# A change to a kernel

A Trainium2 kernel in raw Bass. Each change is traced through the code before it is run; then its result is given, and at the end why.

## The inputs

The reference program's inputs, by name, type and shape:

~~~text
x: float32 [4, 512, 512]
ctx_1024: float32 [4, 512, 256]
L0_attn_w_atten: float32 [1536, 512]
L0_attn_w_proj: float32 [512, 512]
L0_xattn_Wq: float32 [128, 256]
L0_xattn_bq: float32 [128]
L0_xattn_Wk: float32 [128, 256]
L0_xattn_bk: float32 [128]
L0_ffn_W_router: float32 [512, 8]
L0_ffn_We_gate: float32 [8, 512, 352]
L0_ffn_We_up: float32 [8, 512, 352]
L0_ffn_We_down: float32 [8, 352, 512]
L0_ffn_Ws_gate: float32 [512, 704]
L0_ffn_Ws_up: float32 [512, 704]
L0_ffn_Ws_down: float32 [704, 512]
~~~

## The kernel

This version passes the check below. Parts that the changes do not touch are left out, as marked.

~~~python
from contextlib import ExitStack
import numpy as np
import concourse.bass as bass
from concourse import mybir
P = 128
F32 = mybir.dt.float32
F32R = mybir.dt.float32r
I32 = mybir.dt.int32
ALU = mybir.AluOpType
ACT = mybir.ActivationFunctionType
AX_X = mybir.AxisListType.X
BATCHES, TOKENS, DIM = 4, 512, 512
CTX = 256
HEADS, HDIM = 16, 32
EXPERTS, EDIM = 8, 352
SHARED = 2
SLOTS = EXPERTS + SHARED
TT = TOKENS // P
TILES = BATCHES * TT
CC = DIM // P
GROUPS = HEADS * HDIM // P
GH = P // HDIM
STEPS = GROUPS * TT
LEAST = 2
ROUTED_TILES = 2 * TILES + 2 * (EXPERTS - 2)
SLOT_COLS = ROUTED_TILES + 2
GU_SIZE, D_SIZE = SLOTS * 2 * DIM * EDIM, SLOTS * EDIM * DIM
EXP_LAG, DIVIDE_LAG, TURN_LAG, WEIGH_LAG = 1, 2, 3, 4
HCHUNKS = [(f * P, min(P, EDIM - f * P)) for f in range((EDIM + P - 1) // P)]
NF = len(HCHUNKS)
EPS = 1e-5
SCALE = float(HDIM) ** -0.5
MASKED = -1e30
LOWEST = -3e38
def build(nc, x, ctxT, waT, wpT, wqT, wkT, bq, bk, wr, we, cosT, sinT, out):
    with ExitStack() as stack:
        def sb(name, shape, dt=F32):
            return stack.enter_context(nc.sbuf_tensor(name, shape, dt))
        def sem(name):
            return stack.enter_context(nc.semaphore(name))
        acc = sb("acc", [P, TILES, DIM])
        ident = sb("ident", [P, P])
# ... lines 43 to 46 left out
        xn3_d = nc.dram_tensor("xn3_d", [BATCHES * TOKENS, DIM], F32).ap()
        y_d = nc.dram_tensor("y_d", [ROUTED_TILES * P, DIM], F32).ap()
        attention = stack.enter_context(ExitStack())
        def sb(name, shape, dt=F32):
            return attention.enter_context(nc.sbuf_tensor(name, shape, dt))
# ... lines 52 to 60 left out
        v_sb = sb("v_sb", [P, TT, DIM])
        qs = sb("qs", [3 * HDIM, 2, GH, TOKENS], F32R)
        ks = sb("ks", [3 * HDIM, 2, GH, TOKENS], F32R)
        assert WEIGH_LAG == TT
        probs = [sb(f"probs{i}", [P, GH, (i + 1) * P]) for i in range(TT)]
        probsT = [sb(f"probsT{i}", [P, GH, (TT - 1 + i) * P]) for i in range(2)]
        mx = sb("mx", [P, 2, GH])
        nb = sb("nb", [P, 2, GH])
        sums = sb("sums", [P, 2, GH])
        rsum = sb("rsum", [P, 2, GH])
        ctx_sb = sb("ctx_sb", [P, CTX // P, TOKENS])
        wp_sb = sb("wp_sb", [P, CC, DIM])
        wq_sb = sb("wq_sb", [P, CTX // P, P])
        wk_sb = sb("wk_sb", [P, CTX // P, P])
        wr_sb = sb("wr_sb", [P, CC, EXPERTS])
        bias_sb = sb("bias_sb", [P, 2])
        iota8 = sb("iota8", [P, TT, EXPERTS])
        stats = sb("stats", [P, TT, 6])
        mv = sb("mv", [P, TT, 2])
# ... lines 80 to 83 left out
        yT = sb("yT", [P, GROUPS, TOKENS])
# ... lines 85 to 98 left out
        def sb(name, shape, dt=F32):
            return stack.enter_context(nc.sbuf_tensor(name, shape, dt))
# ... lines 101 to 131 left out
        G_BANK, U_BANK, HT_BANK, Y_BANK, COUNT_BANK = 0, 1, 2, 5, 7
# ... lines 133 to 144 left out
        both = sb("both", [P, TILES, EXPERTS])
        tots = sb("tots", [P, TILES, EXPERTS])
        before = sb("before", [P, TILES + 1, EXPERTS])
# ... lines 148 to 159 left out
        ps = stack.enter_context(nc.psum_tensor("ps", [P, 8, 512], F32))
        S_BANK, T_BANK, O_BANK, QK_BANK, X_BANK = 0, 2, 4, 5, 6
        PROJ_BANKS = (S_BANK, S_BANK + 1, X_BANK, X_BANK + 1)
        NEXT_BANK = QK_BANK
        V_BANKS = (O_BANK, T_BANK, T_BANK + 1, O_BANK)
        VALUES = {3 * t + at: (t, chunks) for t in range(TT) for at, chunks in enumerate(((0, 1), (2,), (3,)))}
        VALUE_COPIES = {3 * t + 3: t for t in range(TT)}
        QK_PLACES = {0: (0, (0, 1)), 1: (0, (2, 3)), 3: (1, (0, 1)), 4: (1, (2, 3))}
        ROPE_PLACES = {2: (0, (0,)), 4: (0, (1,)), 5: (1, (0,)), 7: (1, (1,))}
        CTX_QK = {1: 0, 2: 1}
        LN2_TURNS = {4: (0,), 5: (1,), 7: (2,), 8: (3,)}
        ENERGIES = {10: (0,), 11: (1,), 20: (2,), 21: (3,)}
        E_MAX, E_EXP, E_DIVIDE, E_TURN, E_COPY = 1, 2, 4, 5, 7
        MIXES = {28 + TT * t + c: (t, c) for t in range(TT) for c in range(TT)}
        MIX_ADDS = {28 + TT * t + TT: (t,) for t in range(TT)}
# ... lines 175 to 179 left out
        ROUTES = {56 + t: t for t in range(TT)}
        ROUTE, END_ROUTE = 64, 60
        CROSS_PLACES = END_ROUTE + 2
        NEXT_STATS = {22: (0, 1), 23: (2, 3)}
        NEXT_VARIANCE = 24
        NEXT_SCALES = {26: 0, 27: 1, 29: 2, 30: 3}
        NEXT_TURNS = {40: 0, 42: 1, 44: 2, 46: 3}
        NEXT_QK = 48
        PROJECTIONS = {64 + (GROUPS - 1) * t + g: (t, g) for t in range(TT) for g in range(GROUPS - 1)}
        SPLIT_PLACES = (56, 60, 64, 68, 72, 76)
        CONSTS, LANE_PART = 7, 4
        SHARED_PLACES = 1 + 3 * TILES
        NEXT_SPLIT = 15
        ROUTE_PLACE = CROSS_PLACES // 2 - 1
        BOTH_PLACE, COUNT_PLACE, SUM_PLACE, EXPERT_PLACE, SLOT_PLACE, LANE_PLACE = 33, 34, 35, 36, 37, 38
        TABLE_PLACE = LANE_PLACE + 2 * TILES // LANE_PART
        LAG = 2
        def shared_step(place):
            return divmod(place - 1, 3)
        def second_ln(b):
            return b * 3 - 1
        def next_ln(b):
            return 1 if isinstance(b, int) and b == 0 else b * 3
        def third_ln(b, last):
            return b * 3 if last else b * 3 + 1
        def route_place(p):
            return END_ROUTE if isinstance(p, int) and p == BATCHES - 1 else ROUTE
        END_LN = 3 * BATCHES - 2
        def queries_keys(place, b, last, table):
            group, at = divmod(place, STEPS)
            if at in table and group + 1 < GROUPS:
                yield (b, group + 1) + table[at]
            if place - NEXT_QK in table and not last:
                yield (b + 1, 0) + table[place - NEXT_QK]
        x_loaded = sem("x_loaded")
        wa_loaded = sem("wa_loaded")
        tables_loaded = sem("tables_loaded")
        w_loaded = sem("w_loaded")
# ... lines 218 to 229 left out
        qk_used = sem("qk_used")
        rope_link = sem("rope_link")
        rope_sine = sem("rope_sine")
        rope_done = sem("rope_done")
        stacked = sem("stacked")
        s_mm = sem("s_mm")
        s_masked = sem("s_masked")
        nb_done = sem("nb_done")
        exp_done = sem("exp_done")
        rsum_done = sem("rsum_done")
        p_ready = sem("p_ready")
        pT_mm = sem("pT_mm")
        pT_done = sem("pT_done")
        pv_mm = sem("pv_mm")
        yT_done = sem("yT_done")
        proj_mm = sem("proj_mm")
        proj_added = sem("proj_added")
        qk2_mm = sem("qk2_mm")
        qk2_done = sem("qk2_done")
        e_mm = sem("e_mm")
# ... lines 250 to 283 left out
        waited = sem("waited")
        def pass_wait(eng):
            eng.nop().then_inc(waited, 1)
        W_LOADS = 7
        STACK = 2 * 3 * GH * 16
        ROUTER_LINKS = 19
        ROPE_LINKS = 4
        def weight_chunks(gu, d):
            return ([gu[:, i:i + 2, :] for i in range(0, 2 * CC, 2)] +
                    [d[:, 0:NF - 1, :], d[0:HCHUNKS[-1][1], NF - 1, :]])
        WC = CC + 2
        RAW = 3 * 16
        def block_range(eng, e):
            lo = eng.value_load(first_i[0:1, bass.ds(e, 1)], min_val=0, max_val=ROUTED_TILES - LEAST)
            hi = eng.value_load(first_i[0:1, bass.ds(e + 1, 1)], min_val=LEAST, max_val=ROUTED_TILES)
            return lo, hi
# ... lines 300 to 303 left out
        NCTX = CTX // P
        block = stack.enter_context(nc.Block())
        @block.sync
        def _(sp):
            sp.dma_start(acc[:, 0:TT, :], x_v[0]).then_inc(x_loaded, 16)
            def load_context(p):
                sp.wait_ge(xn3_stored, p * 16 + 1)
                sp.dma_start(ctx_sb[:], ctx_v[:, bass.ds(p * NCTX, NCTX), :]).then_inc(ctx_loaded, 16)
            def stack_heads(b, g):
                for i, (stacks, parts) in enumerate(((qs, (rope_b, rope_b, rope_a)), (ks, (rope_b, rope_a, rope_b)))):
                    sp.wait_ge(rope_done, b * (2 * GROUPS) + (2 * g + i + 1))
                    for j, part in enumerate(parts):
                        for h in range(GH):
                            sp.dma_start(stacks[j * HDIM:(j + 1) * HDIM, g % 2, h, :].bitcast(F32),
                                         part[i][h * HDIM:(h + 1) * HDIM, :]).then_inc(stacked, 16)
            def store_xn3(p, ln):
                sp.wait_ge(ln_xn, ln * TT + TT)
                sp.dma_start(xn3_v[:, bass.ds(p * TT, TT), :], xn[:]).then_inc(xn3_stored, 16)
# ... lines 322 to 336 left out
            def load_weights(s):
                if not isinstance(s, int) or s:
                    sp.wait_ge(lo_made, s * WC)
                f0, fn = HCHUNKS[-1]
                sp.dma_start(gu_raw[:], gu_v[:, bass.ds(s * (2 * CC), 2 * CC), :]).then_inc(raw_loaded, 16)
                sp.dma_start(d_raw[:, 0:NF - 1, :], d_v[bass.ds(s * EDIM, (NF - 1) * P), :]
                             .rearrange("(f p) n -> p f n", p=P)).then_inc(raw_loaded, 16)
                sp.dma_start(d_raw[0:fn, NF - 1, :], d_v[bass.ds(s * EDIM + f0, fn), :]).then_inc(raw_loaded, 16)
            def beside(b, p, last=False):
                if p is not None:
                    load_context(p)
                for g in range(1, GROUPS):
                    stack_heads(b, g)
                if last:
                    load_weights(0)
                if p is not None:
                    store_xn3(p, third_ln(b, last))
                if not last:
                    stack_heads(b + 1, 0)
# ... lines 356 to 359 left out
            def load_tokens(j):
                t = j % TILES
                if j:
                    sp.wait_ge(shared.x_turned, j)
                sp.dma_start(shared.x[:], xn3_v[:, t, :]).then_inc(shared.x_loaded, 16)
            BEFORE_LAST = 9
# ... lines 366 to 377 left out
            def store_tiles(e):
                lo, hi = block_range(sp, e)
                with sp.Fori(lo, hi) as j:
                    sp.wait_ge(routed.y_out, j + 2)
                    sp.dma_start(y_d[bass.ds(j * P, P), :], y_sb[:]).then_inc(y_stored, 16)
# ... lines 383 to 405 left out
        def _(pool):
# ... lines 407 to 417 left out
            def root(ln):
                pool.wait_ge(ln_var, ln + 1)
                nc.gpsimd.tensor_tensor(rstd[:], veps[:], power[:], ALU.pow).then_inc(ln_rstd, 1)
            def rotate(b, g):
                for i in range(2):
                    e = b * (2 * GROUPS) + (2 * g + i)
                    low, high = rope_a[i], rope_b[i]
                    pool.wait_ge(rope_link, e * ROPE_LINKS + 1)
                    nc.gpsimd.tensor_tensor(low[:], low[:], sin_sb[:], ALU.mult).then_inc(rope_sine, 1)
                    pool.wait_ge(rope_link, e * ROPE_LINKS + 4)
                    nc.gpsimd.tensor_tensor(low[:].bitcast(F32R), low[:], high[:], ALU.subtract).then_inc(rope_done, 1)
            def beside(b, last=False):
                if not isinstance(b, int) or b:
                    root(second_ln(b))
                rotate(b, 1)
                rotate(b, 2)
                if not last:
                    root(next_ln(b))
                rotate(b, 3)
                if not isinstance(b, int) or b:
                    root(third_ln(b, last))
                if not last:
                    rotate(b + 1, 0)
# ... lines 441 to 466 left out
            def gather(j):
                nc.gpsimd.tensor_copy(table_cur[:], table[:, bass.ds(j, 1)]).then_inc(cur_copied, 1)
                pool.wait_ge(cur_copied, j + 1)
                pass_wait(pool)
                pool.indirect_dma_start(out=routed.x[:], out_offset=None, in_=xn3_d,
                                        in_offset=bass.IndirectOffsetOnAxis(ap=table_cur[:, 0:1], axis=0))\
                    .then_inc(routed.x_loaded, 16)
            gather(0)
            total = pool.value_load(first_i[0:1, EXPERTS:EXPERTS + 1], min_val=EXPERTS * LEAST, max_val=ROUTED_TILES)
            with pool.Fori(0, total) as j:
                pool.wait_ge(routed.x_turned, j + 1)
                pass_wait(pool)
                gather(j + 1)
            pool.wait_ge(y_all, 1)
# ... lines 481 to 488 left out
        def _(act):
            def copy_turned(dst, ln, tiles, banks=(X_BANK, X_BANK + 1)):
                for t in tiles:
                    act.wait_ge(ln_tr, ln * TT + t + 1)
                    nc.scalar.copy(dst[:, :, t * P:(t + 1) * P],
                                   ps[:, banks[t % 2], :].rearrange("p (c n) -> p c n", c=CC)).then_inc(ln_xnT, 1)
            def exponentials(b, n, h):
                w = (n % TT + 1) * P
                if h == 0:
                    act.wait_ge(nb_done, b * STEPS + n + 1)
                pr = probs[n % TT][:, h, 0:w]
                nc.scalar.activation(pr, pr, ACT.Exp, bias=nb[:, n % 2, h:h + 1], scale=SCALE,
                                     accum_out=sums[:, n % 2, h:h + 1]).then_inc(exp_done, 1)
            def copy_probsT(b, n, h):
                w = (n % TT + 1) * P
                if n >= 2 and h == 0:
                    act.wait_ge(pv_mm, b * STEPS + n - 1)
                act.wait_ge(pT_mm, b * HEADS * TT + GH * n + h + 1)
                nc.scalar.copy(probsT[n % 2][:, h, 0:w], ps[:, T_BANK + h % 2, 0:w]).then_inc(pT_done, 1)
            def copy_yT(b, n):
                if n % TT == TT - 1:
                    act.wait_ge(pv_mm, b * STEPS + n + 1)
                    nc.scalar.copy(yT[:, n // TT, :], ps[:, O_BANK, :]).then_inc(yT_done, 1)
            def cross(p, ln2, ln3, place):
                if place - 1 in CTX_QK:
                    i = CTX_QK[place - 1]
                    act.wait_ge(qk2_mm, p * 2 + i + 1)
                    nc.scalar.activation((q2, k2)[i][:], ps[:, X_BANK + i, :], ACT.Identity, bias=bias_sb[:, i:i + 1],
                                         scale=1.0).then_inc(qk2_done, 1)
                copy_turned(xn_xT, ln2, LN2_TURNS.get(place - 1, ()))
                for t in ENERGIES.get(place - E_EXP, ()):
                    act.wait_ge(e_nb, p * TT + t + 1)
                    nc.scalar.activation(att[:, t % 2, :], ps[:, X_BANK + t % 2, :], ACT.Exp, bias=a_nb[:, t:t + 1],
                                         scale=1.0, accum_out=a_sums[:, t:t + 1]).then_inc(e_exp, 1)
                for t in ENERGIES.get(place - E_COPY, ()):
                    act.wait_ge(aT_mm, p * TT + t + 1)
                    nc.scalar.copy(attT[:, :, t * P:(t + 1) * P],
                                   ps[:, X_BANK + t % 2, :].rearrange("p (c n) -> p c n", c=TT)).then_inc(aT_done, 1)
                copy_turned(xn_xT, ln3, LN3_TURNS.get(place - 1, ()))
                if place == route_place(p):
                    act.wait_ge(r_shift, p + 1)
                    nc.scalar.activation(r_sc[:], r_t[:], ACT.Exp).then_inc(r_exp, 1)
            def high_part(n, buf, i):
                src, dst = weight_chunks(gu_raw, d_raw)[i], weight_chunks(gu_hi[buf], d_hi[buf])[i]
                nc.scalar.copy(dst, src).then_inc(hi_made, 1)
            def copy_values(b, place):
                if place in VALUE_COPIES:
                    t = VALUE_COPIES[place]
                    act.wait_ge(v_mm, b * TT + t + 1)
                    nc.scalar.copy(v_sb[:, t, :], ps[:, V_BANKS[t], :]).then_inc(v_done, 1)
            def attend(b, p, last=False):
                if p is None:
                    for place in range(STEPS):
                        copy_values(b, place)
                for r in range(STEPS + WEIGH_LAG):
                    for h in range(GH):
                        if 0 <= r - EXP_LAG < STEPS:
                            exponentials(b, r - EXP_LAG, h)
                        if 0 <= r - TURN_LAG < STEPS:
                            copy_probsT(b, r - TURN_LAG, h)
                        place = GH * r + h
                        if p is not None:
                            copy_values(b, place)
                        if p is not None:
                            cross(p, second_ln(b), third_ln(b, last), place)
                        if place - 1 in NEXT_TURNS and not last:
                            act.wait_ge(qk_mm, b * (2 * GROUPS) + 2 * GROUPS)
                            copy_turned(xnT, next_ln(b), (NEXT_TURNS[place - 1],), (NEXT_BANK, NEXT_BANK))
                        if place in SPLIT_PLACES and last:
                            if place == SPLIT_PLACES[0]:
                                act.wait_ge(raw_loaded, RAW)
                                act.wait_ge(stacked, BATCHES * GROUPS * STACK)
                            high_part(0, 0, SPLIT_PLACES.index(place))
                    if 0 <= r - WEIGH_LAG < STEPS:
                        copy_yT(b, r - WEIGH_LAG)
            copy_turned(xnT, 0, range(TT))
            attend(0, None)
            act.wait_ge(w_loaded, 16 * W_LOADS)
            with act.Fori(1, BATCHES - 1) as b:
                attend(b, b - 1)
            attend(BATCHES - 1, BATCHES - 2, last=True)
            def split(n, buf):
                act.wait_ge(raw_loaded, n * RAW + RAW)
                for i in range(WC):
                    high_part(n, buf, i)
            def turn(path, j):
                act.wait_ge(path.x_turned, j + 1)
                nc.scalar.copy(path.xT_hi[:], ps[:, path.xT_bank, :].rearrange("p (c n) -> p c n", c=CC))\
                    .then_inc(path.xT_hi_done, 1)
            def silu(path, j):
                act.wait_ge(path.gu_mm, j + 1)
                nc.scalar.activation(sg[:], ps[:, G_BANK, 0:EDIM], ACT.Silu).then_inc(path.sg_done, 1)
            def hidden_high(path, j):
                act.wait_ge(path.hT_mm, j + 1)
                nc.scalar.copy(h_hi[:], ps[:, HT_BANK, 0:NF * P].rearrange("p (f n) -> p f n", f=NF))\
                    .then_inc(path.h_hi_done, 1)
            def put_routed(j):
                act.wait_ge(routed.y_mm, j + 1)
                act.wait_ge(y_stored, j * 16 + 16)
                nc.scalar.copy(y_sb[:], ps[:, Y_BANK, :]).then_inc(routed.y_out, 1)
            turn(shared, 0)
            for place in range(SHARED_PLACES):
# ... lines 591 to 598 left out
                if place - NEXT_SPLIT in range(WC):
                    if place == NEXT_SPLIT:
                        act.wait_ge(raw_loaded, 2 * RAW)
                    high_part(1, 1, place - NEXT_SPLIT)
            hidden_high(shared, TILES - 1)
            turn(routed, 0)
            act.wait_ge(slots_ready, 2)
            for e in range(EXPERTS):
                lo, hi = block_range(act, e)
# ... lines 608 to 614 left out
                if e == 0:
                    act.wait_ge(shared.y_mm, TILES)
                split(e + 2, e % 2)
                with act.Fori(lo + 1, hi) as j:
# ... lines 619 to 631 left out
        def _(pe):
            pe.wait_ge(consts, 3)
            def turn_tile(ln, t, src, bank):
                for c in range(CC):
                    last = nc.tensor.transpose(ps[:, bank, c * P:(c + 1) * P], src[:, t, c * P:(c + 1) * P], ident[:])
                last.then_inc(ln_tr, 1)
            def turn_ln(ln, tiles, src, free):
                for t in tiles:
                    pe.wait_ge(ln_xn, ln * TT + t + 1)
                    if t < 2:
                        pe.wait_ge(free[t][0], free[t][1])
                    else:
                        pe.wait_ge(ln_xnT, ln * TT + t - 1)
                    turn_tile(ln, t, src, X_BANK + t % 2)
            def turn_next(b, t):
                ln = next_ln(b)
                pe.wait_ge(ln_xn, ln * TT + t + 1)
                if t == 0:
                    pe.wait_ge(qk_used, b * (2 * GROUPS) + 2 * GROUPS)
                else:
                    pe.wait_ge(ln_xnT, ln * TT + t)
                turn_tile(ln, t, xn1, NEXT_BANK)
            def project_qk(b, g, i, chunks):
                e = 2 * g + i
                if chunks[0] == 0 and (not isinstance(b, int) or b or e):
                    pe.wait_ge(qk_used, b * (2 * GROUPS) + e)
                for c in chunks:
                    col = i * DIM + g * P
                    last = nc.tensor.matmul(ps[:, QK_BANK, :], wa_sb[:, c, col:col + P], xnT[:, c, :],
                                            start=(c == 0), stop=(c == CC - 1))
                if CC - 1 in chunks:
                    last.then_inc(qk_mm, 1)
            def scores(b, n, h):
                g, i = divmod(n, TT)
                w = max((i + 1) * P, 2 * P)
                if h == 0:
                    pe.wait_ge(stacked, b * (GROUPS * STACK) + (g + 1) * STACK)
                if n or h >= 2:
                    pe.wait_ge(s_masked, b * HEADS * TT + GH * n + h - 1)
                nc.tensor.matmul(ps[:, S_BANK + h % 2, 0:w], qs[:, g % 2, h, i * P:(i + 1) * P],
                                 ks[:, g % 2, h, 0:w],
                                 start=True, stop=True).then_inc(s_mm, 1)
            def turn_probs(b, n, h):
                pe.wait_ge(p_ready, b * HEADS * TT + GH * n + h + 1)
                if n or h >= 2:
                    pe.wait_ge(pT_done, b * HEADS * TT + GH * n + h - 1)
                for j in range(n % TT + 1):
                    last = nc.tensor.transpose(ps[:, T_BANK + h % 2, j * P:(j + 1) * P],
                                               probs[n % TT][:, h, j * P:(j + 1) * P], ident[:])
                last.then_inc(pT_mm, 1)
            def weigh(b, n, j):
                g, i = divmod(n, TT)
                if j == 0:
                    pe.wait_ge(pT_done, b * HEADS * TT + GH * n + GH)
                    if i == 0 and g >= 1:
                        pe.wait_ge(yT_done, b * GROUPS + g)
                for h in range(GH):
                    last = nc.tensor.matmul(ps[h * HDIM:(h + 1) * HDIM, O_BANK, i * P:(i + 1) * P],
                                            v_sb[:, j, g * P + h * HDIM:g * P + (h + 1) * HDIM],
                                            probsT[n % 2][:, h, j * P:(j + 1) * P],
                                            start=(j == 0), stop=(j == i), skip_group_check=True)
                if j == i:
                    last.then_inc(pv_mm, 1)
            def project_out(b, t, g):
                out_mm = nc.tensor.matmul(ps[:, PROJ_BANKS[t], :], yT[:, g, t * P:(t + 1) * P], wp_sb[:, g, :],
                                          start=(g == 0), stop=(g == GROUPS - 1))
                if g == GROUPS - 1:
                    out_mm.then_inc(proj_mm, 1)
            def project_last(p):
                pe.wait_ge(yT_done, p * GROUPS + GROUPS)
                for t in range(TT):
                    project_out(p, t, GROUPS - 1)
            def cross(p, ln2, ln3, place):
                if place in CTX_QK:
                    i = CTX_QK[place]
                    w = (wq_sb, wk_sb)[i]
                    pe.wait_ge(ctx_loaded, p * 16 + 16)
                    pe.wait_ge(proj_added, p * TT + TT)
                    for c in range(NCTX):
                        last = nc.tensor.matmul(ps[:, X_BANK + i, :], w[:, c, :], ctx_sb[:, c, :],
                                                start=(c == 0), stop=(c == NCTX - 1))
                    last.then_inc(qk2_mm, 1)
                turn_ln(ln2, LN2_TURNS.get(place, ()), xn, [(qk2_done, p * 2 + 1), (qk2_done, p * 2 + 2)])
                for t in ENERGIES.get(place, ()):
                    if t < 2:
                        pe.wait_ge(ln_xnT, ln2 * TT + TT)
                    else:
                        pe.wait_ge(aT_done, p * TT + t - 1)
                    nc.tensor.matmul(ps[:, X_BANK + t % 2, :], q2[:, t * P:(t + 1) * P], k2[:], start=True, stop=True)\
                        .then_inc(e_mm, 1)
                for t in ENERGIES.get(place - E_TURN, ()):
                    pe.wait_ge(a_ready, p * TT + t + 1)
                    for c in range(TT):
                        last = nc.tensor.transpose(ps[:, X_BANK + t % 2, c * P:(c + 1) * P],
                                                   att[:, t % 2, c * P:(c + 1) * P], ident[:])
                    last.then_inc(aT_mm, 1)
                if place in MIXES:
                    t, c = MIXES[place]
                    if c == 0 and t < 2:
                        pe.wait_ge(aT_done, p * TT + TT)
                    elif c == 0:
                        pe.wait_ge(xm_added, p * TT + t - 1)
                    mix = nc.tensor.matmul(ps[:, X_BANK + t % 2, :], xn_xT[:, c, t * P:(t + 1) * P], attT[:, c, :],
                                           start=(c == 0), stop=(c == TT - 1))
                    if c == TT - 1:
                        mix.then_inc(xm_mm, 1)
                turn_ln(ln3, LN3_TURNS.get(place, ()), xn, [(xm_added, p * TT + TT - 1), (xm_added, p * TT + TT)])
                if place in ROUTES:
                    t = ROUTES[place]
                    pe.wait_ge(ln_xnT, ln3 * TT + TT)
                    for c in range(CC):
                        last = nc.tensor.matmul(ps[:, X_BANK, t * EXPERTS:(t + 1) * EXPERTS],
                                                xn_xT[:, c, t * P:(t + 1) * P], wr_sb[:, c, :],
                                                start=(c == 0), stop=(c == CC - 1))
                    if t == TT - 1:
                        last.then_inc(r_mm, 1)
            def values(b, place):
                if place in VALUES:
                    t, chunks = VALUES[place]
                    if place == 3 * (TT - 1):
                        pe.wait_ge(v_done, b * TT + 1)
                    for c in chunks:
                        v = nc.tensor.matmul(ps[:, V_BANKS[t], :], xnT[:, c, t * P:(t + 1) * P],
                                             wa_sb[:, c, 2 * DIM:3 * DIM], start=(c == 0), stop=(c == CC - 1))
                    if CC - 1 in chunks:
                        v.then_inc(v_mm, 1)
            def attend(b, p, last=False):
                if p is None:
                    pe.wait_ge(ln_xnT, TT)
                else:
                    project_last(p)
                if p is None:
                    for place in range(STEPS):
                        values(b, place)
                for r in range(STEPS + WEIGH_LAG):
                    if r == 0 and p is not None:
                        pe.wait_ge(proj_added, p * TT + 2)
                    if r == TURN_LAG:
                        pe.wait_ge(v_done, b * TT + (TT - 1))
                    if r == WEIGH_LAG:
                        pe.wait_ge(v_done, b * TT + TT)
                    for h in range(GH):
                        if r < STEPS:
                            scores(b, r, h)
                        if 0 <= r - WEIGH_LAG < STEPS and h <= (r - WEIGH_LAG) % TT:
                            weigh(b, r - WEIGH_LAG, h)
                        if 0 <= r - TURN_LAG < STEPS:
                            turn_probs(b, r - TURN_LAG, h)
                        place = GH * r + h
                        if p is not None:
                            values(b, place)
                        if place in PROJECTIONS:
                            t, g = PROJECTIONS[place]
                            if g == 0 and t == 0:
                                if p is None:
                                    pe.wait_ge(w_loaded, 16 * W_LOADS)
                                pe.wait_ge(s_masked, b * (HEADS * TT) + HEADS * TT)
                                pe.wait_ge(yT_done, b * GROUPS + (GROUPS - 1))
                            if g == 0 and t == 2 and p is not None:
                                pe.wait_ge(r_shift, p + 1)
                                pe.wait_ge(ln_xnT, third_ln(b, last) * TT + TT)
                            project_out(b, t, g)
                        if place == NEXT_QK and not last:
                            pe.wait_ge(ln_xnT, next_ln(b) * TT + TT)
                        for what in queries_keys(place, b, last, QK_PLACES):
                            project_qk(*what)
                        if p is not None:
                            cross(p, second_ln(b), third_ln(b, last), place)
                        if place in NEXT_TURNS and not last:
                            turn_next(b, NEXT_TURNS[place])
# ... lines 802 to 812 left out
            def turn(path, j):
                pe.wait_ge(path.x_loaded, j * 16 + 16)
                for c in range(CC):
                    last = nc.tensor.transpose(ps[:, path.xT_bank, c * P:(c + 1) * P], path.x[:, c * P:(c + 1) * P], ident[:])
                last.then_inc(path.x_turned, 1)
            def gate_up(path, j, buf, chunks=range(CC)):
                if chunks[0] == 0:
                    pe.wait_ge(path.xT_done, j + 1)
                for c in chunks:
                    for i, (xT, w) in enumerate(((path.xT_hi, gu_hi[buf]), (path.xT_hi, gu_lo[buf]), (path.xT_lo, gu_hi[buf]))):
                        for m, bank in enumerate((G_BANK, U_BANK)):
                            last = nc.tensor.matmul(ps[:, bank, 0:EDIM], xT[:, c, :], w[:, m * CC + c, :],
                                                    start=(c == 0 and i == 0), stop=(c == CC - 1 and i == 2))
                if chunks[-1] == CC - 1:
                    last.then_inc(path.gu_mm, 1)
            def down(path, j, buf):
                pe.wait_ge(path.hT_done, j + 1)
                for f, (f0, fn) in enumerate(HCHUNKS):
                    for i, (h, w) in enumerate(((h_hi, d_hi[buf]), (h_hi, d_lo[buf]), (h_lo, d_hi[buf]))):
                        last = nc.tensor.matmul(ps[:, Y_BANK, :], h[0:fn, f, :], w[0:fn, f, :],
                                                start=(f == 0 and i == 0), stop=(f == NF - 1 and i == 2))
                last.then_inc(path.y_mm, 1)
            def turn_hidden(path, j):
                pe.wait_ge(path.h_done, j + 1)
                for f in range(NF):
                    last = nc.tensor.transpose(ps[:, HT_BANK, f * P:(f + 1) * P], hidden[:, f * P:(f + 1) * P], ident[:])
                last.then_inc(path.hT_mm, 1)
# ... lines 840 to 913 left out
        def _(dve):
# ... lines 915 to 917 left out
            def tile_stats(b, ln, t):
                nc.vector.bn_stats(stats[:, t, :], acc[:, bass.ds(b * TT + t, 1), :]
                                   .rearrange("p o d -> p (o d)")).then_inc(ln_stats, 1)
            def variances(ln):
                per = 2 * TT
                dve.wait_ge(ln_stats, ln * per + TT)
                pass_wait(dve)
                for t in range(TT):
                    nc.vector.bn_aggr(mv[:, t, :], stats[:, t, :]).then_inc(ln_stats, 1)
                dve.wait_ge(ln_stats, ln * per + per)
                nc.vector.tensor_scalar(veps[:], mv[:, :, 1], EPS, None, ALU.add).then_inc(ln_var, 1)
            def scale(dst, b, ln, t):
                if t == 0:
                    if not isinstance(ln, int) or ln:
                        dve.wait_ge(ln_tr, ln * TT)
                    dve.wait_ge(ln_rstd, ln + 1)
                nc.vector.tensor_scalar(dst[:, t, :], acc[:, bass.ds(b * TT + t, 1), :]
                                        .rearrange("p o d -> p (o d)"), mv[:, t, 0:1], rstd[:, t:t + 1],
                                        ALU.subtract, ALU.mult).then_inc(ln_xn, 1)
            swap = [i ^ 1 for i in range(32)]
            def rope(b, g, i, steps):
# ... lines 939 to 941 left out
                if 0 in steps:
                    if not isinstance(b, int) or b or g:
                        dve.wait_ge(stacked, b * (GROUPS * STACK) + g * STACK)
                    dve.wait_ge(qk_mm, b * (2 * GROUPS) + e + 1)
                    pass_wait(dve)
                    nc.vector.stream_shuffle(low[:], raw, swap).then_inc(rope_link, 1)
                    nc.vector.tensor_tensor(high[:], raw, cos_sb[:], ALU.mult).then_inc(rope_link, 1)
                    dve.wait_ge(rope_link, links + 2)
                    dve.nop().then_inc(qk_used, 1)
# ... lines 951 to 955 left out
            def mask_and_max(b, n, h):
                i = n % TT
                w = (i + 1) * P
                dve.wait_ge(s_mm, b * HEADS * TT + GH * n + h + 1)
                if n >= WEIGH_LAG:
                    dve.wait_ge(pT_mm, b * HEADS * TT + GH * (n - WEIGH_LAG) + h + 1)
                pass_wait(dve)
                nc.vector.tensor_tensor_reduce(probs[n % TT][:, h, 0:w], ps[:, S_BANK + h % 2, 0:w],
                                               mask[:, TOKENS - w:], 1.0, LOWEST, ALU.add, ALU.max,
                                               mx[:, n % 2, h:h + 1]).then_inc(s_masked, 1)
                if h == GH - 1:
                    dve.wait_ge(s_masked, b * HEADS * TT + GH * n + GH)
                    nc.vector.tensor_scalar(nb[:, n % 2, :], mx[:, n % 2, :], -SCALE, None, ALU.mult).then_inc(nb_done, 1)
            def divide(b, n, h):
                w = (n % TT + 1) * P
                if h == 0:
                    dve.wait_ge(exp_done, b * HEADS * TT + GH * n + GH)
                    nc.vector.reciprocal(rsum[:, n % 2, :], sums[:, n % 2, :]).then_inc(rsum_done, 1)
                    dve.wait_ge(rsum_done, b * STEPS + n + 1)
                pr = probs[n % TT][:, h, 0:w]
                nc.vector.tensor_scalar(pr, pr, rsum[:, n % 2, h:h + 1], None, ALU.mult).then_inc(p_ready, 1)
            def add_to_residual(b, t, bank, ready, added):
                dve.wait_ge(ready, b * TT + t + 1)
                tile = acc[:, bass.ds(b * TT + t, 1), :].rearrange("p o d -> p (o d)")
                nc.vector.tensor_tensor(tile, tile, ps[:, bank, :], ALU.add).then_inc(added, 1)
            def after_projection(p, ln):
                for t in range(TT):
                    add_to_residual(p, t, PROJ_BANKS[t], proj_mm, proj_added)
                    dve.wait_ge(proj_added, p * TT + t + 1)
                    pass_wait(dve)
                    tile_stats(p, ln, t)
                variances(ln)
            def route(b, parts=(0, 1, 2)):
                count = [(0, 4, 11)[parts[0]]]
                def link(ins):
                    count[0] += 1
                    ins.then_inc(r_link, 1)
                    dve.wait_ge(r_link, b * ROUTER_LINKS + count[0])
                def wide(m):
                    return m.unsqueeze(2).to_broadcast([P, TT, EXPERTS])
# ... lines 996 to 1004 left out
                def pick(k, values, scratch):
                    tiles = bass.ds(b * TT, TT)
                    link(nc.vector.tensor_reduce(r_m[:], values, AX_X, ALU.max))
                    link(nc.vector.tensor_copy(weight[:, k, tiles], r_m[:]))
                    link(nc.vector.tensor_tensor(scratch, values, wide(r_m[:]), ALU.is_lt))
                    link(nc.vector.scalar_tensor_tensor(out=scratch, in0=scratch, scalar=float(EXPERTS),
                                                        in1=iota8[:], op0=ALU.mult, op1=ALU.add))
                    link(nc.vector.tensor_reduce(r_m[:], scratch, AX_X, ALU.min))
                    link(nc.vector.tensor_tensor(r_oh[:], iota8[:], wide(r_m[:]), ALU.is_equal))
                    link(nc.vector.tensor_copy(onehot[:, k, tiles, :], r_oh[:]))
# ... lines 1015 to 1021 left out
            def cross(p, ln2, ln3, place):
                if place in LN2_SCALES:
                    if LN2_SCALES[place] == 0:
                        dve.wait_ge(xn3_stored, p * 16 + 1)
                    scale(xn, p, ln2, LN2_SCALES[place])
                for t in ENERGIES.get(place - E_MAX, ()):
                    dve.wait_ge(e_mm, p * TT + t + 1)
                    nc.vector.tensor_reduce(a_mx[:, t:t + 1], ps[:, X_BANK + t % 2, :], AX_X, ALU.max)\
                        .then_inc(e_max, 1)
                    dve.wait_ge(e_max, p * TT + t + 1)
                    nc.vector.tensor_scalar(a_nb[:, t:t + 1], a_mx[:, t:t + 1], -1.0, None, ALU.mult)\
                        .then_inc(e_nb, 1)
                for t in ENERGIES.get(place - E_DIVIDE, ()):
                    dve.wait_ge(e_exp, p * TT + t + 1)
                    nc.vector.reciprocal(a_rsum[:, t:t + 1], a_sums[:, t:t + 1]).then_inc(e_rsum, 1)
                    dve.wait_ge(e_rsum, p * TT + t + 1)
                    nc.vector.tensor_scalar(att[:, t % 2, :], att[:, t % 2, :], a_rsum[:, t:t + 1], None,
                                            ALU.mult).then_inc(a_ready, 1)
                for t in MIX_ADDS.get(place, ()):
                    add_to_residual(p, t, X_BANK + t % 2, xm_mm, xm_added)
                if place in LN3_STATS:
                    dve.wait_ge(xm_added, p * TT + LN3_STATS[place] + 1)
                    pass_wait(dve)
                    tile_stats(p, ln3, LN3_STATS[place])
                if place == LN3_VARIANCE:
                    variances(ln3)
                if place in LN3_SCALES:
                    scale(xn, p, ln3, LN3_SCALES[place])
                if place == route_place(p):
                    route(p)
            def low_part(n, buf, i):
                dve.wait_ge(hi_made, n * WC + (i + 1))
                src, high, dst = (weight_chunks(gu, d)[i] for gu, d in
                                  ((gu_raw, d_raw), (gu_hi[buf], d_hi[buf]), (gu_lo[buf], d_lo[buf])))
                nc.vector.tensor_tensor(dst, src, high.bitcast(F32), ALU.subtract).then_inc(lo_made, 1)
            def attend(b, p, last=False):
                if p is not None:
                    after_projection(p, second_ln(b))
                for r in range(STEPS + WEIGH_LAG):
                    for h in range(GH):
                        if 0 <= r - DIVIDE_LAG < STEPS:
                            divide(b, r - DIVIDE_LAG, h)
                        if r < STEPS:
                            mask_and_max(b, r, h)
                        place = GH * r + h
                        for what in queries_keys(place, b, last, ROPE_PLACES):
                            rope(*what)
                        if p is not None:
                            cross(p, second_ln(b), third_ln(b, last), place)
                        if not last:
                            for t in NEXT_STATS.get(place, ()):
                                if t == 0 and p is None:
                                    dve.wait_ge(w_loaded, 16 * W_LOADS)
                                    pass_wait(dve)
                                tile_stats(b + 1, next_ln(b), t)
                            if place == NEXT_VARIANCE:
                                variances(next_ln(b))
                            if place in NEXT_SCALES:
                                scale(xn1, b + 1, next_ln(b), NEXT_SCALES[place])
                        if place in SPLIT_PLACES and last:
                            low_part(0, 0, SPLIT_PLACES.index(place))
            for t in range(TT):
                tile_stats(0, 0, t)
            variances(0)
            for t in range(TT):
                scale(xn1, 0, 0, t)
            dve.wait_ge(tables_loaded, 32)
            for i in range(2):
                rope(0, 0, i, range(2))
            attend(0, None)
            with dve.Fori(1, BATCHES - 1) as b:
# ... lines 1093 to 1099 left out
            def link(ins):
                count[0] += 1
                ins.then_inc(d_link, 1)
                dve.wait_ge(d_link, count[0])
            within = ps[:, COUNT_BANK, 0:P].rearrange("p (t e) -> p t e", e=EXPERTS)
            def add_choices():
                dve.wait_ge(xn3_stored, 16 * BATCHES + 1)
                nc.vector.tensor_tensor(both[:], onehot[:, 0], onehot[:, 1], ALU.add).then_inc(both_done, 1)
                link(nc.vector.memset(before[:, 0, :], 0.0))
                link(nc.vector.memset(first[:, 0:1], 0.0))
# ... lines 1110 to 1121 left out
            def place_experts():
                link(nc.vector.tensor_tensor(more[:], before[:, TILES, :].unsqueeze(2)
                                             .to_broadcast([P, EXPERTS, TILES - LEAST]), steps[:], ALU.is_gt))
                link(nc.vector.tensor_reduce(nblk[:], more[:], AX_X, ALU.add))
                link(nc.vector.tensor_scalar(nblk[:], nblk[:], float(LEAST), None, ALU.add))
                for e in range(EXPERTS):
                    link(nc.vector.tensor_tensor(first[:, e + 1:e + 2], first[:, e:e + 1], nblk[:, e:e + 1], ALU.add))
                link(nc.vector.tensor_copy(first_i[:], first[:]))
                link(nc.vector.tensor_scalar(first_row[:], first[:, 0:EXPERTS], float(P), None, ALU.mult))
# ... lines 1131 to 1144 left out
            def mark_columns(k):
                part = in_column[:, k * TILES:(k + 1) * TILES, :]
                link(nc.vector.tensor_tensor(part, column_f[:, k * TILES:(k + 1) * TILES].unsqueeze(2)
                                             .to_broadcast([P, TILES, SLOT_COLS]),
                                             columns[:].unsqueeze(1).to_broadcast([P, TILES, SLOT_COLS]), ALU.is_equal))
                nc.vector.tensor_tensor(part, part.bitcast(F32), tok[:].unsqueeze(2).to_broadcast([P, TILES, SLOT_COLS]),
                                        ALU.mult).then_inc(columns_made, 1)
            def mark_lanes(part):
                at = slice(part * LANE_PART, (part + 1) * LANE_PART)
                nc.vector.tensor_tensor(in_lane[:, at, :], lane_f[:, at].unsqueeze(2).to_broadcast([P, LANE_PART, P]),
                                        lanes[:].unsqueeze(1).to_broadcast([P, LANE_PART, P]),
                                        ALU.is_equal).then_inc(lanes_made, 1)
            def turn(path, j):
                dve.wait_ge(path.xT_hi_done, j + 1)
                nc.vector.tensor_tensor(path.xT_lo[:], ps[:, path.xT_bank, :].rearrange("p (c n) -> p c n", c=CC),
                                        path.xT_hi[:].bitcast(F32), ALU.subtract).then_inc(path.xT_done, 1)
            def gate_by_up(path, j):
                dve.wait_ge(path.sg_done, j + 1)
                nc.vector.tensor_tensor(hidden[:, 0:EDIM], sg[:], ps[:, U_BANK, 0:EDIM], ALU.mult).then_inc(path.h_done, 1)
            def hidden_low(path, j):
                dve.wait_ge(path.h_hi_done, j + 1)
                nc.vector.tensor_tensor(h_lo[:], ps[:, HT_BANK, 0:NF * P].rearrange("p (f n) -> p f n", f=NF),
                                        h_hi[:].bitcast(F32), ALU.subtract).then_inc(path.hT_done, 1)
            def add_shared(j):
                dve.wait_ge(shared.y_mm, j + 1)
                if j >= TILES:
                    dve.wait_ge(shared.y_out, j - TILES + 2)
                nc.vector.tensor_tensor(acc[:, j % TILES, :], acc[:, j % TILES, :], ps[:, Y_BANK, :], ALU.add)\
                    .then_inc(shared.y_out, 1)
# ... lines 1174 to 1255 left out
def rope_tables():
    theta = (1.0 / np.float32(10000.0) ** (np.arange(0, HDIM, 2, dtype=np.float32) / np.float32(HDIM))).astype(np.float32)
    angle = np.outer(np.arange(TOKENS, dtype=np.float32), theta).astype(np.float32)
    by_feature = np.repeat(np.arange(HDIM // 2), 2)
    sign = np.tile(np.array([-1.0, 1.0], np.float32), HDIM // 2)
    cos = np.cos(angle)[:, by_feature].T
    sin = (np.sin(angle)[:, by_feature] * sign).T
    return (np.ascontiguousarray(np.tile(cos, (GH, 1)), np.float32),
            np.ascontiguousarray(np.tile(sin, (GH, 1)), np.float32))
def kernel(**inputs):
# ... lines 1266 to 1286 left out
    args = [nc.dram_tensor(k, v.shape, mybir.dt.from_np(v.dtype), kind="ExternalInput").ap() for k, v in arrays.items()]
    out = nc.dram_tensor("out", (BATCHES * TOKENS, DIM), F32, kind="ExternalOutput").ap()
# ... lines 1289 to 1292 left out
~~~

## The check

Each version is built for the chip and then run in the instruction-level simulator with its race detector on. The run must end, and the outputs must be finite and agree with the reference within bounds. A version can fail by a data race, a semaphore race, a deadlock, NaN or inf, wrong values, a read of memory that it has not written, or a refusal by the build. The simulator fills memory that was never written with NaN and refuses most reads of bytes that still belong to an earlier tile. The race detector takes semaphore waits and drains, with what follows from them, as order. Queue order serves between TensorE's matmuls and transposes, except in the row-tile case below; on another engine it does not order a compute instruction's write after an earlier compute instruction's read, whatever the distance. It also counts as data races, when nothing orders them, two engines on one PSUM bank and 32-partition quadrant, reads included; two matmuls from different row tiles of one tiling mode into one bank and quadrant; and two Pool instructions in which different Q7 cores both read or both write the same 16 partitions, the cores being counted from each operand's start partition. A wait on an engine's compute instruction covers its earlier compute instructions. Most reads of SBUF or PSUM bytes last written under another tensor's name are refused, padding included.

## Change 1, to the kernel above

~~~diff
--- before.py
+++ after.py
@@ -25,7 +25,7 @@
 ROUTED_TILES = 2 * TILES + 2 * (EXPERTS - 2)
 SLOT_COLS = ROUTED_TILES + 2
 GU_SIZE, D_SIZE = SLOTS * 2 * DIM * EDIM, SLOTS * EDIM * DIM
-EXP_LAG, DIVIDE_LAG, TURN_LAG, WEIGH_LAG = 1, 2, 3, 4
+EXP_LAG, INVERT_LAG, TURN_LAG, WEIGH_LAG = 1, 2, 3, 4
 HCHUNKS = [(f * P, min(P, EDIM - f * P)) for f in range((EDIM + P - 1) // P)]
 NF = len(HCHUNKS)
 EPS = 1e-5
@@ -67,7 +67,7 @@
         mx = sb("mx", [P, 2, GH])
         nb = sb("nb", [P, 2, GH])
         sums = sb("sums", [P, 2, GH])
-        rsum = sb("rsum", [P, 2, GH])
+        inverse = sb("inverse", [P, TT, P])
         ctx_sb = sb("ctx_sb", [P, CTX // P, TOKENS])
         wp_sb = sb("wp_sb", [P, CC, DIM])
         wq_sb = sb("wq_sb", [P, CTX // P, P])
@@ -205,6 +205,10 @@
         def route_place(p):
             return END_ROUTE if isinstance(p, int) and p == BATCHES - 1 else ROUTE
         END_LN = 3 * BATCHES - 2
+        INVERSE_COLS = [slice(TOKENS - P, TOKENS)] * (TT - 1) + [slice(TOKENS - 2 * P, TOKENS - P)]
+        def turned_inverses(r):
+            n = r - TURN_LAG
+            return ([n - 1] if 0 < n <= STEPS and n % TT == 0 else []) + ([n] if 0 <= n < STEPS and n % TT < TT - 1 else [])
         def queries_keys(place, b, last, table):
             group, at = divmod(place, STEPS)
             if at in table and group + 1 < GROUPS:
@@ -236,8 +240,9 @@
         s_masked = sem("s_masked")
         nb_done = sem("nb_done")
         exp_done = sem("exp_done")
-        rsum_done = sem("rsum_done")
-        p_ready = sem("p_ready")
+        inverted = sem("inverted")
+        inverse_mm = sem("inverse_mm")
+        inverse_done = sem("inverse_done")
         pT_mm = sem("pT_mm")
         pT_done = sem("pT_done")
         pv_mm = sem("pv_mm")
@@ -505,10 +510,13 @@
                     act.wait_ge(pv_mm, b * STEPS + n - 1)
                 act.wait_ge(pT_mm, b * HEADS * TT + GH * n + h + 1)
                 nc.scalar.copy(probsT[n % 2][:, h, 0:w], ps[:, T_BANK + h % 2, 0:w]).then_inc(pT_done, 1)
-            def copy_yT(b, n):
-                if n % TT == TT - 1:
-                    act.wait_ge(pv_mm, b * STEPS + n + 1)
-                    nc.scalar.copy(yT[:, n // TT, :], ps[:, O_BANK, :]).then_inc(yT_done, 1)
+            def copy_inverse(b, n):
+                g, i = divmod(n, TT)
+                if n == 0 and (not isinstance(b, int) or b):
+                    act.wait_ge(proj_mm, b * TT)
+                act.wait_ge(inverse_mm, b * STEPS + n + 1)
+                nc.scalar.copy(yT[:, g, i * P:(i + 1) * P], ps[:, T_BANK, INVERSE_COLS[i]])\
+                    .then_inc(inverse_done, 1)
             def cross(p, ln2, ln3, place):
                 if place - 1 in CTX_QK:
                     i = CTX_QK[place - 1]
@@ -546,6 +554,9 @@
                             exponentials(b, r - EXP_LAG, h)
                         if 0 <= r - TURN_LAG < STEPS:
                             copy_probsT(b, r - TURN_LAG, h)
+                        if h == 0:
+                            for n in turned_inverses(r):
+                                copy_inverse(b, n)
                         place = GH * r + h
                         if p is not None:
                             copy_values(b, place)
@@ -559,8 +570,6 @@
                                 act.wait_ge(raw_loaded, RAW)
                                 act.wait_ge(stacked, BATCHES * GROUPS * STACK)
                             high_part(0, 0, SPLIT_PLACES.index(place))
-                    if 0 <= r - WEIGH_LAG < STEPS:
-                        copy_yT(b, r - WEIGH_LAG)
             copy_turned(xnT, 0, range(TT))
             attend(0, None)
             act.wait_ge(w_loaded, 16 * W_LOADS)
@@ -672,13 +681,21 @@
                                  ks[:, g % 2, h, 0:w],
                                  start=True, stop=True).then_inc(s_mm, 1)
             def turn_probs(b, n, h):
-                pe.wait_ge(p_ready, b * HEADS * TT + GH * n + h + 1)
+                pe.wait_ge(exp_done, b * HEADS * TT + GH * n + h + 1)
                 if n or h >= 2:
                     pe.wait_ge(pT_done, b * HEADS * TT + GH * n + h - 1)
+                if h == 2:
+                    pe.wait_ge(inverse_done, b * STEPS + n + (n % TT < TT - 1))
                 for j in range(n % TT + 1):
                     last = nc.tensor.transpose(ps[:, T_BANK + h % 2, j * P:(j + 1) * P],
                                                probs[n % TT][:, h, j * P:(j + 1) * P], ident[:])
                 last.then_inc(pT_mm, 1)
+            def turn_inverse(b, n):
+                pe.wait_ge(inverted, b * STEPS + n + 1)
+                if n == STEPS - 1:
+                    pe.wait_ge(pT_done, (b + 1) * HEADS * TT)
+                nc.tensor.transpose(ps[:, T_BANK, INVERSE_COLS[n % TT]], inverse[:, n % TT, :], ident[:])\
+                    .then_inc(inverse_mm, 1)
             def weigh(b, n, j):
                 g, i = divmod(n, TT)
                 if j == 0:
@@ -777,6 +794,9 @@
                             weigh(b, r - WEIGH_LAG, h)
                         if 0 <= r - TURN_LAG < STEPS:
                             turn_probs(b, r - TURN_LAG, h)
+                        if h == 0:
+                            for n in turned_inverses(r):
+                                turn_inverse(b, n)
                         place = GH * r + h
                         if p is not None:
                             values(b, place)
@@ -966,14 +986,19 @@
                 if h == GH - 1:
                     dve.wait_ge(s_masked, b * HEADS * TT + GH * n + GH)
                     nc.vector.tensor_scalar(nb[:, n % 2, :], mx[:, n % 2, :], -SCALE, None, ALU.mult).then_inc(nb_done, 1)
-            def divide(b, n, h):
-                w = (n % TT + 1) * P
-                if h == 0:
-                    dve.wait_ge(exp_done, b * HEADS * TT + GH * n + GH)
-                    nc.vector.reciprocal(rsum[:, n % 2, :], sums[:, n % 2, :]).then_inc(rsum_done, 1)
-                    dve.wait_ge(rsum_done, b * STEPS + n + 1)
-                pr = probs[n % TT][:, h, 0:w]
-                nc.vector.tensor_scalar(pr, pr, rsum[:, n % 2, h:h + 1], None, ALU.mult).then_inc(p_ready, 1)
+            def invert(b, n):
+                dve.wait_ge(exp_done, b * HEADS * TT + GH * n + GH)
+                if not isinstance(b, int) or b or n >= TT:
+                    dve.wait_ge(inverse_mm, b * STEPS + n - TT + 1)
+                pass_wait(dve)
+                nc.vector.reciprocal(inverse[:, n % TT, :].rearrange("p (h d) -> p h d", h=GH),
+                                     sums[:, n % 2, :].unsqueeze(2).to_broadcast([P, GH, HDIM])).then_inc(inverted, 1)
+            def normalise(b, g):
+                dve.wait_ge(pv_mm, b * STEPS + g * TT + TT)
+                dve.wait_ge(inverse_done, b * STEPS + g * TT + TT)
+                pass_wait(dve)
+                nc.vector.tensor_tensor(yT[:, g, :], ps[:, O_BANK, :], yT[:, g, :], ALU.mult)\
+                    .then_inc(yT_done, 1)
             def add_to_residual(b, t, bank, ready, added):
                 dve.wait_ge(ready, b * TT + t + 1)
                 tile = acc[:, bass.ds(b * TT + t, 1), :].rearrange("p o d -> p (o d)")
@@ -1059,8 +1084,8 @@
                     after_projection(p, second_ln(b))
                 for r in range(STEPS + WEIGH_LAG):
                     for h in range(GH):
-                        if 0 <= r - DIVIDE_LAG < STEPS:
-                            divide(b, r - DIVIDE_LAG, h)
+                        if h == 0 and 0 <= r - INVERT_LAG < STEPS:
+                            invert(b, r - INVERT_LAG)
                         if r < STEPS:
                             mask_and_max(b, r, h)
                         place = GH * r + h
@@ -1080,6 +1105,8 @@
                                 scale(xn1, b + 1, next_ln(b), NEXT_SCALES[place])
                         if place in SPLIT_PLACES and last:
                             low_part(0, 0, SPLIT_PLACES.index(place))
+                    if r - WEIGH_LAG >= 0 and (r - WEIGH_LAG) % TT == TT - 1:
+                        normalise(b, (r - WEIGH_LAG) // TT)
             for t in range(TT):
                 tile_stats(0, 0, t)
             variances(0)
~~~

### Trace

1. The hunks in the diff's order.
 - Constants: `DIVIDE_LAG` becomes `INVERT_LAG`, still 2.
 - Buffers: `rsum` [P,2,GH] (32 bytes per partition) gives way to `inverse` [P,TT,P] (2048 bytes).
 - Helpers: `INVERSE_COLS` and `turned_inverses(r)` are new.
 - Semaphores: `rsum_done` and `p_ready` go; `inverted`, `inverse_mm` and `inverse_done` come.
 - ACT: `copy_yT` (reads bank 4, increments `yT_done`) gives way to `copy_inverse` (reads bank 2, writes `yT`).
 - ACT loop: `copy_inverse` runs at h == 0, after `copy_probsT`; the old call at the end of r goes.
 - PE: `turn_probs` waits on `exp_done`, and at h == 2 on `inverse_done`; `turn_inverse` is a new transpose into `T_BANK` (bank 2).
 - PE loop: `turn_inverse` runs at h == 0, just after `turn_probs`.
 - DVE: `divide` gives way to `invert`; `normalise` multiplies bank 4 by `yT` in place.
 - DVE loop: `invert` at h == 0, `normalise` at the end of r = 7, 11, 15 and 19.

2. Schedule of `turned_inverses`, with n = r - 3. r=3 gives [0], r=4 [1], r=5 [2], r=6 (n=3) nothing, r=7 (n=4) [3, 4], r=15 (n=12) [11, 12], r=18 (n=15) nothing, r=19 (n=16) [15]. Every n from 0 to 15 occurs once, in order, and r=19 lies inside `range(STEPS + WEIGH_LAG)` = 20. The counts `b * STEPS + n + 1` therefore match on PE, ACT and DVE.

3. Columns. For i = 0, 1, 2 the probabilities fill 0:128, 0:256 or 0:384 of bank 2, and the inverse goes to 384:512. For i = 3 they fill all 512, so that inverse waits one step and goes to 256:384, beside step n=4, which uses 0:128, and inverse 4 at 384:512. No bytes overlap.

4. Values. `inverse[token, i, h*32+d]` is 1/sums[token, h]; turned, it is [h*32+d, token], the layout that `weigh` gives bank 4 (`ps[h * HDIM:(h + 1) * HDIM, O_BANK, i * P:(i + 1) * P]`). Dividing after the sum over keys gives the same result. `inverse` is written by `invert` before `turn_inverse` reads it, through `inverted`, and `copy_inverse` fills all four column blocks of `yT[:, g, :]` before `normalise` waits `inverse_done` at `g * TT + TT`.

5. Operand legality. `reciprocal` reads and writes SBUF fp32 with a step-0 source. `normalise` has one PSUM input and one SBUF input on VectorE, within the one-PSUM-input limit. The in-place output has the same pattern as its input. The transposes are 128 by 128 fp32.

6. Is `sums` overwritten early? `exponentials` for n+2 waits `nb_done` for n+2, which DVE issues at r=n+2, h=3, after `invert(n)` at r=n+2, h=0. The wait covers the earlier DVE instruction. Closed.

7. Is `inverse` overwritten early? `dve.wait_ge(inverse_mm, b * STEPS + n - TT + 1)`: n=4 needs 1, so inverse 0 has been turned; n=7 at DVE r=9 needs 4, given at PE r=7. Closed without a cycle, since PE at r=7 needs DVE only through masks of r=7 and `inverted` up to 5, issued at r=6.

8. Is `yT` overwritten while the previous batch's projection reads it? At n == 0 ACT waits `proj_mm` at `b * TT`, so all four projections have ended. `normalise` writes after `inverse_done`. The next group's `weigh` at i == 0 waits `yT_done`, which now follows DVE's read of bank 4. Closed.

9. Does any wait hang? `turn_probs(n, 2)` waits `inverse_done` at n + 1 when i < 3, and at n when i = 3: n=0 needs 1, n=3 needs 3, n=4 needs 5. ACT issues copies 3 and 4 at r=7, h=0, ahead of the h=2 work. `normalise` for g=0 at the end of DVE r=7 waits `pv_mm` at 4, from `weigh(0, 3, 3)` at PE r=7, h=3; PE gets there with masks of r=7, issued earlier on DVE. At r=19 `turn_inverse(15)` waits `pT_done` at `(b+1)*64`, met by ACT at r=18. No cycle appears.

10. Who uses bank 2 around each new transpose? At PE r=3, h=0 the order is `turn_probs(b, 0, 0)`, incrementing `pT_mm` to 1, then `turn_inverse(b, 0)`, writing bank 2 columns 384:512. ACT at r=3, h=0 runs `copy_probsT(b, 0, 0)`: it waits `pT_mm` at 1 and reads `ps[:, T_BANK + h % 2, 0:w]`, bank 2 columns 0:128. Is the ACT read ordered with the second transpose?
 - Transpose before copy: the `pT_mm` increment sits on the earlier transpose. A wait covers earlier instructions, not the later `turn_inverse`. ACT waits `inverse_mm` only in `copy_inverse`, after this copy.
 - Copy before transpose: `turn_inverse` waits `inverted` at 1 and nothing else for n = 0. `invert(b, 0)` on DVE follows `exp_done` at 4, the exponentials of step 0, which say nothing of the later copy. The wait on `pT_done` is guarded by `if n == STEPS - 1`.
 - Other paths: `exponentials(b, 2, 0)`, ahead of the copy on ACT, waits `nb_done` at 3, which places `invert(b, 0)` before the copy. That frees the transpose to run at the very moment of the copy; it orders nothing.
 Both touch all 128 partitions, hence the same bank and quadrants, at disjoint columns. The Trainium skill's page on PSUM says a TensorE write and a ScalarE read on one bank and quadrant collide whatever the columns; hardware does not arbitrate.

11. Does the same hold on later trips? At r=4 `turn_inverse(1)` stands against `copy_probsT(1, 0)`, with `inverted` at 2 as its only wait: the same pair. At r=7 `turn_inverse(3)` and `turn_inverse(4)` both stand against `copy_probsT(4, 0)`, and `copy_inverse(3)`, released by `inverse_mm` at 4, reads bank 2 while `turn_inverse(4)` may write it. At r=19 the `pT_done` wait does order the last transpose after all probability copies.

12. The other side of bank 2: `turn_probs(n, 2)` waits `pT_done` for h=0 and `inverse_done`, so it follows both ACT reads. For i = 3, `turn_probs(n + 1, 0)` waits `pT_done` at `GH * (n + 1) - 1`, covering copy (n, 2). These close, so the conflict is confined to the h=0 copy and to consecutive inverse copies.

13. Space grows by 2016 bytes per partition; the total cannot be formed because buffer declarations are left out. Left-out lines may hold other uses of the removed names; none is printed.

14. Weighing. Semaphore counts, values and slot reuse hold, and no hang was found. The missing order between `copy_probsT(b, 0, 0)` on ACT and `turn_inverse(b, 0)` on PE, both in bank 2, exists from the first batch at r=3 and follows from the printed waits on any schedule. The race detector counts two engines on one bank and quadrant without order as a data race, so a data race by PSUM bank conflict is forecast as the first failure.

Verdict before the run: it fails with a data race (chance of passing: 4 in 100).

### Result

The version failed with a data race.

~~~text
PsumBankConflict: PSUM bank conflict (core 0): Activation READ(ps) and the earlier PE WRITE(ps) both use PSUM bank 2, partitions 0-31, and nothing orders them: the earlier instruction is PE instruction #63 and engine Activation is only synchronized with PE instructions through #62.
Prior Instruction I-3108 :  PE Matmult wait:S[inverted]>=1 out=[dt.float32@ps_set+1408:[[4096, 128], [1, 128]]] in=[dt.float32@ident_set:[[128, 128], [1, 128]], dt.float32@inverse_set:[[512, 128], [1, 128]]] start_tensor_calc=True stop_tensor_calc=True is_transpose=True tile_size=(128, 128) tile_position=(0, 0)  update:S[inverse_mm]++1
Current Instruction I-1089 : ACT TensorCopy wait:S[pT_mm]>=1 out=[dt.float32@probsT0_set:[[1536, 128], [1, 128]]] in=[dt.float32@ps_set+1024:[[4096, 128], [1, 128]]]  update:S[pT_done]++1
~~~

## Trying a fix

Step 10 found it: PE #63, I-3108, is `turn_inverse(0, 0)`, released by `inverted` at 1; ACT I-1089 is `copy_probsT(0, 0, 0)`, covered only through PE #62 by `pT_mm`. Both use bank 2. Step 11's consecutive inverse copies need order as well.

~~~diff
--- before.py
+++ after.py
@@ -693,6 +693,6 @@
             def turn_inverse(b, n):
                 pe.wait_ge(inverted, b * STEPS + n + 1)
-                if n == STEPS - 1:
-                    pe.wait_ge(pT_done, (b + 1) * HEADS * TT)
+                pe.wait_ge(pT_done, b * HEADS * TT + min(GH * (n + (n % TT == TT - 1)) + 1, HEADS * TT))
+                pe.wait_ge(inverse_done, b * STEPS + n)
                 nc.tensor.transpose(ps[:, T_BANK, INVERSE_COLS[n % TT]], inverse[:, n % TT, :], ident[:])\
                     .then_inc(inverse_mm, 1)
~~~

Inverse 0 now waits for `pT_done` at 1; inverses 3 and 4 wait for 17, and inverse 15 for 64. Inverse 4 also waits for `inverse_done` at 4. ACT reaches these copies without later PE work, so no cycle appears. Left-out buffer reuse after attention, shifted by the 2016 bytes and by `yT_done` moving to DVE, remains the main risk, but success is likelier. Chance of passing: 76 in 100.

The patched version passed the check.

The pass shows that, with the two waits in place, every bank 2 pair the run exercised is ordered; the patched version was not run on a chip. The patch cures the fault. PE now holds each inverse but the last of a batch until ACT's h == 0 copy ends; the last one already waited for all the copies. No run tested the `inverse_done` wait alone, so its need rests on the printed order. A wait on `inverse_mm` in `copy_probsT` at h == 0 was another place, which no run tried.

## Why change 1 failed

The deciding rule is the one that the PSUM page of the Trainium skill states and the check applies: two engines may not touch one bank and quadrant together, even at disjoint columns. Before the change, `turn_probs` was the bank's only writer in a batch once its values were copied, and PE's `pT_done` waits and ACT's `pT_mm` waits held writes and copies apart. A chip could be harmed too, where the two overlap: that page measures `PSUM_COLLISION` and wrong reads.

The trace in hindsight. Steps 10 and 11 decided it and hold. Step 11's second pair, `turn_inverse(4)` against `copy_inverse(3)`, was real, but the run stopped before reaching it. In the patched version `turn_inverse(4)` waits `inverse_done` at 4, which orders it after that copy.

The passing run supports steps 7 and 9 on hangs. Step 13 left the space total and the unprinted lines open; the build's acceptance settles space, and the pass showed no fault in the unprinted lines.

To carry over. When another TensorE write into a PSUM bank is issued after the one whose increment releases a second engine's access to that bank, check that some wait orders the new write before or after that access wherever the two share a quadrant, even at disjoint columns.
